# A change to a kernel

A Trainium2 kernel in raw Bass. Each change is traced through the code before it is run; then its result is given, and at the end why.

## The inputs

The reference program's inputs, by name, type and shape:

~~~text
x: float32 [1250, 512]
src: int32 [41250]
dst: int32 [41250]
L0_gnn_W1: float32 [512, 1024]
L0_gnn_att_src1: float32 [8, 128]
L0_gnn_att_dst1: float32 [8, 128]
L0_gnn_b1: float32 [1024]
L0_gnn_W2: float32 [1024, 512]
L0_gnn_att_src2: float32 [8, 64]
L0_gnn_att_dst2: float32 [8, 64]
L0_gnn_b2: float32 [512]
L1_gnn_Wq: float32 [2, 512, 512]
L1_gnn_bq: float32 [2, 512]
L1_gnn_Wk: float32 [2, 512, 512]
L1_gnn_Wv: float32 [2, 512, 512]
L1_gnn_Wo: float32 [2, 512, 512]
L1_gnn_bo: float32 [2, 512]
L1_gnn_W1: float32 [2, 256, 512]
L1_gnn_b1: float32 [2, 256]
L1_gnn_W2: float32 [2, 512, 256]
L1_gnn_b2: float32 [2, 512]
L1_gnn_g1: float32 [2, 512]
L1_gnn_beta1: float32 [2, 512]
L1_gnn_g2: float32 [2, 512]
L1_gnn_beta2: float32 [2, 512]
L1_gnn_ln_g: float32 [512]
L1_gnn_ln_b: float32 [512]
~~~

## The kernel

This version passes the check below. Parts that the changes do not touch are left out, as marked.

~~~python
import itertools
import math
from contextlib import ExitStack, contextmanager
import concourse.bass as bass
from concourse import mybir
ALU = mybir.AluOpType
ACT = mybir.ActivationFunctionType
AX_X = mybir.AxisListType.X
F32 = mybir.dt.float32
F32R = mybir.dt.float32r
F16 = mybir.dt.float16
BF16 = mybir.dt.bfloat16
# ... lines 13 to 20 left out
EXP_LN = "natural_log_exp_and_others"
# ... lines 22 to 50 left out
def wait_item(eng, sem, step, ago=0):
# ... lines 52 to 60 left out
class Kernel:
# ... lines 62 to 70 left out
    def sb(self, name, shape, dt=F32):
        return self.ctx.enter_context(self.nc.sbuf_tensor(name, shape, dt))
    def sem(self, name):
        self.stage_sems.append(self.nc.alloc_semaphore(name))
        return self.stage_sems[-1]
# ... lines 76 to 87 left out
def stage_front(k, ends, x_cols, w, w_turned, atts, x_sb, gat, a_src_rows, log_rows):
    nc, P, T, N, E, H = k.nc, k.P, k.T, k.N, k.E, k.H
    G, R, W, RING, SUMS = k.groups, k.reach, k.span, 40, 3
# ... lines 91 to 95 left out
    K, M = w.shape[0] // 128, w.shape[1]
    CH = M // H
# ... lines 98 to 104 left out
    ROWS = G + 1
# ... lines 106 to 115 left out
    with k.stage("stage_front") as ctx:
        def sb(what, shape, dt=F32):
            return ctx.enter_context(nc.sbuf_tensor(f"{what}_fr", shape, dt))
# ... lines 119 to 122 left out
        x_high = gat.at("x1_high", [128, 2, K, P], F32R, gat.ROWS + 8 * K * M)
# ... lines 124 to 139 left out
        att = sb("att", [CH, 2, H])
# ... lines 141 to 513 left out
def stage_count_all(k):
    nc, P, T, N = k.nc, k.P, k.T, k.N
    name = "count_all"
    R = divisor(k.chunks, 8)
    groups = k.chunks // R
    batches = [(R * b // 3, R * (b + 1) // 3) for b in range(3)]
    with k.stage("stage_count_all") as ctx:
# ... lines 521 to 561 left out
        def _(act):
            act.sem_inc(sums_free, 2)
            def group(t, g):
                done = (t * groups + g) * R
                for b in range(len(batches) + 1):
                    if b < len(batches):
                        lo, hi = batches[b]
                        for r in range(lo, hi):
                            act.activation(distance[:, r], k.node_row[0:P, bass.ds(t * P, P)], ACT.Abs,
                                           bias=k.minus_targets[:, bass.ds(k.pad_left + g * R + r, 1)]).then_inc(distance_done, 1)
# ... lines 572 to 581 left out
            def save(t, slot):
                act.wait_ge(hot_free, (t + 1) * groups * R + R)
                act.copy(k.log_counts[:, t, :], sums(slot, 0, N)).then_inc(sums_free, 1)
# ... lines 585 to 596 left out
def stage_logs(k, log_rows):
    nc, P, T, N = k.nc, k.P, k.T, k.N
    with k.stage("stage_logs") as ctx:
        logs = ctx.enter_context(nc.sbuf_tensor("logs", [P, 2, N], F32))
# ... lines 601 to 617 left out
        def _(sp):
            sp.wait_ge(rows_done, T)
            for t in range(T):
                own = slice(t * P, (t + 1) * P)
                sp.dma_start(log_rows[own, own], plain_diag[:, t]).then_inc(diag_stored, 16)
            sp.wait_ge(diag_stored, 16 * T)
        @block.gpsimd
        def _(pool):
            pool.memset(least[:], LEAST_COUNT).then_inc(least_set, 1)
            pool.sem_inc(tile_done, 2)
            with pool.Fori(0, T // 2) as i:
                for slot in range(2):
                    t = i * 2 + slot
                    pool.wait_ge(tile_done, t + 1)
                    pool.tensor_tensor(loop_counts[:, slot], diag(t), k.ident[0:P, 0:P], ALU.add).then_inc(loops_added, 1)
        @block.scalar
        def _(act):
            act.preload_act_table_set(EXP_LN)
            act.wait_ge(least_set, 1)
            def step(s):
# ... lines 638 to 641 left out
                act.activation(loop_logs[:, s.slot], loop_counts[:, s.slot], ACT.Ln, bias=least[:]).then_inc(logs_ready, 1)
# ... lines 643 to 666 left out
class GatBuffers:
    def __init__(self, k, ctx, hidden):
# ... lines 669 to 675 left out
        places = [nc.sbuf_base + (-nc.sbuf_base) % 32]
        for size in sizes:
            places.append(places[-1] + size)
        ctx.enter_context(nc.sbuf_tensor("gat_room", [128, sum(sizes) // 4], F32))
# ... lines 680 to 692 left out
def stage_gat(k, gat, w2, bias1, atts, bias2, x, a_src_rows, log_rows, turned_w, next_w, next_source):
# ... lines 694 to 699 left out
    K = w2.shape[0] // 128
# ... lines 701 to 703 left out
    A = gat.EARLY
# ... lines 705 to 711 left out
    CH = (gat.hidden // H, w2.shape[1] // H)
    with k.stage("stage_gat") as ctx:
        def sb(what, shape, dt=F32):
            return ctx.enter_context(nc.sbuf_tensor(f"{what}_gat", shape, dt))
# ... lines 716 to 723 left out
        x_high = [gat.at(f"x_high{i}_gat", [128, K, P], F32R, work + i * gat.padded(8 * N) + slot) for i in range(2)]
# ... lines 725 to 744 left out
        max_done, early_exp_done, logs_done, shift_done, added, stats_done, moments_done, spread_done, deviation_done, \
            next_loaded, next_high_done, next_low_done = (
                k.sem(f"{what}_gat") for what in ("max_done", "early_exp_done", "logs_done", "shift_done", "added", "stats_done",
# ... lines 748 to 810 left out
        def _(sp):
# ... lines 812 to 815 left out
            def store_logs(t):
                for a, b in ((0, t * P), ((t + 1) * P, N)):
                    for lo, hi in row_parts(P) if b > a else ():
                        sp.dma_start(log_rows[t * P + lo:t * P + hi, a:b], k.log_counts[lo:hi, t, a:b]).then_inc(logs_stored, 16)
# ... lines 820 to 947 left out
        def _(act):
# ... lines 949 to 953 left out
            def save_turned(u):
# ... lines 955 to 961 left out
                act.copy(probs_t_slot(u).rearrange("p (b c) n -> p b (c n)", c=2), turned(u)).then_inc(probs_saved, 1)
            def save_out(u):
# ... lines 964 to 967 left out
                act.activation(result, out_bank(u), ACT.Copy, scale=inverse[:, column(u)]).then_inc(final_done, 1)
            def copy_out(u):
# ... lines 970 to 973 left out
                act.copy(out_cols[:, pair % 2], cols_bank(pair)).then_inc(out_copied, 1)
# ... lines 975 to 982 left out
            def cut_w(c):
                if c % 2 == 0:
                    act.wait_ge(w_loaded[c // 2], 16)
                act.copy(w_high[:, c], w_rows[:, c]).then_inc(w_high_done, 1)
            def cut_next(c):
                if c == 0:
                    act.wait_ge(next_loaded, 16)
                act.copy(next_w[1][:, c], next_w[0][:, c]).then_inc(next_high_done, 1)
# ... lines 991 to 1015 left out
            def cut_x(t):
                act.wait_ge(y_done, t + 1)
                act.copy(x_high[t % 2][:], y_slots[t % 2][:]).then_inc(x_high_done, 1)
            def save_h(t):
                act.wait_ge(h_summed, t + 1)
                act.copy(h2[:, t], h_bank(t)).then_inc(h_saved, 1)
            def save_src(t):
                act.wait_ge(a_turned, t + 1)
                act.copy(a_src_t[:, own_cols(t)], a_bank(t))
                act.activation(a_low_t[:, own_cols(t)], a_bank(t), ACT.Copy, scale=NEG_SLOPE).then_inc(a_saved, 1)
            def save_spread(j):
# ... lines 1027 to 1029 left out
                act.activation(gat.pair[0:P, 0, 1, a:b], spread_bank(j), ACT.Copy, scale=NEG_SLOPE).then_inc(spread_saved, 1)
# ... lines 1031 to 1082 left out
        def _(dve):
            def ramp(u):
# ... lines 1085 to 1097 left out
                dve.scalar_tensor_tensor(probs[:, u % PROBS], gat.pair[0:P, head % 2, 0], (gat.gap1, gap2)[layer][:, t, head:head + 1],
                                         gat.pair[0:P, head % 2, 1], ALU.add, ALU.max).then_inc(ramp_done, 1)
            def mask(u):
                t = place(u)[2]
                dve.wait_ge(ramp_done, u + 1)
                dve.tensor_tensor_reduce(probs[:, u % PROBS], probs[:, u % PROBS], k.log_counts[:, t],
                                         -1.0, -FLOOR, ALU.add, ALU.min, neg_max[:, column(u)]).then_inc(masked, 1)
            def safe(u):
                dve.wait_ge(exp_done, u + 1)
                dve.tensor_scalar(sums_safe[:, column(u)], sums[:, column(u)], TINY, None, ALU.add).then_inc(sum_safe, 1)
# ... lines 1108 to 1110 left out
            def safe_pair(u):
                both = slice(u % COLUMNS, u % COLUMNS + 2)
                dve.wait_ge(exp_done, u + 2)
                dve.tensor_scalar(sums_safe[:, both], sums[:, both], TINY, None, ALU.add).then_inc(sum_safe, 2)
# ... lines 1115 to 1157 left out
            def shift_early():
# ... lines 1159 to 1161 left out
                dve.tensor_tensor(early_shift[:], early_max[:], early_logs[:], ALU.subtract).then_inc(shift_done, 1)
                dve.wait_ge(shift_done, 1)
# ... lines 1164 to 1169 left out
            def spread_early():
# ... lines 1171 to 1174 left out
                dve.tensor_scalar(early_spread[:], gat.moments[:, :, 1], EPS, None, ALU.add).then_inc(spread_done, 1)
# ... lines 1176 to 1182 left out
            def weigh_atts(t):
# ... lines 1184 to 1188 left out
                for i, (weighed, done) in enumerate(((src_weighed, src_done), (dst_weighed, dst_done))):
                    if t >= 1:
                        dve.wait_ge(done, t)
                    dve.tensor_tensor(h_att[:, i], h2[:, t], att_rows[:, i], ALU.mult).then_inc(weighed, 1)
# ... lines 1193 to 1204 left out
            dve.tensor_scalar(gap2[:], a_all[:, :, 1], 1.0 - NEG_SLOPE, None, ALU.mult).then_inc(gap_done, 1)
            attend(1)
class LayerBuffers:
    def __init__(self, k, ctx, gat, base, hidden):
        nc, P, T, N, D, H = k.nc, k.P, k.T, k.N, k.D, k.H
        C, W, CH = D // 128, 2 * P, D // H
# ... lines 1211 to 1214 left out
        self.k_high, self.k_low = base, base + 4 * C * N
        self.w1 = base + 8 * C * N
        self.wk = gat.HIDDEN
        self.x_high = self.wk + 2 * weight
# ... lines 1219 to 1221 left out
        self.y, self.v_rows = gat.ROWS, gat.ROWS + gat.HALF
# ... lines 1223 to 1231 left out
        ctx.enter_context(nc.sbuf_tensor("layer_room", [128, (self.e + 8 * D - base) // 4], F32))
    def at(self, name, shape, dt, place):
        return self.nc.alloc_sbuf_tensor_at(name, shape, dt, offset=place)
    def halves(self, name, ins, outs, place):
        high = self.at(f"{name}_high", [128, ins, outs], F32R, place)
        low = self.at(f"{name}_low", [128, ins, outs], F32R, place + 4 * ins * outs)
        rows = self.at(f"{name}_rows", [128, ins, outs], F32, place + 4 * ins * outs)
        return rows, high, low
def three_passes(pe, out, x_high, x_low, w_high, w_low, first, last):
    pe.matmul(out, w_high, x_high, start=first, stop=False)
# ... lines 1242 to 1248 stand in the diff
    SCALE = float(CH) ** -0.5
    closing = k.layer == 0
    A = gat.EARLY
    LATE = range(A, T)
    def sb(what, shape, dt=F32):
        return ctx.enter_context(nc.sbuf_tensor(f"{what}_qkv{k.layer}", shape, dt))
    def at(what, shape, dt, place):
        return places.at(f"{what}_qkv{k.layer}", shape, dt, place)
    x_high, x_low = (at(what, [128, 2, C, W], F32R, place) for what, place in (("x_high", places.x_high), ("x_low", places.x_low)))
    q = at("q", [128, C, W], F32, places.q)
    bias, scaled_bias = sb("bias", [128, C]), sb("scaled_bias", [128, C])
    bias_loaded, bias_scaled, high_done, low_done, q_summed, k_summed, v_summed, q_saved, q_high_done, \
        q_low_done, k_high_done, k_low_done, v_saved = (
            k.sem(f"{what}_qkv{k.layer}") for what in ("bias_loaded", "bias_scaled", "high_done", "low_done", "q_summed",
# ... lines 1263 to 1268 stand in the diff
        e = at("e", [P, 2, D], F32, places.e)
        neg_max, sums, shift, logs_of = (sb(what, [P, T]) for what in ("neg_max", "sums", "shift", "logs_of"))
        stats, moments = sb("stats", [P, T - A, 6]), sb("moments", [P, T - A, 2])
        spread, deviation, inverse = (sb(what, [P, T - A]) for what in ("spread", "deviation", "inverse"))
        max_done, exp_done, logs_done, shift_done, added, stats_done, moments_done, spread_done, deviation_done, \
            inverse_done, normed, turned, cols_saved, rows_stored = (
                k.sem(f"{what}_qkv{k.layer}") for what in (
                    "max_done", "exp_done", "logs_done", "shift_done", "added", "stats_done", "moments_done", "spread_done",
# ... lines 1277 to 1292 left out
    def nodes(s):
        return slice(s * W, (s + 1) * W)
    def project_sync(sp):
        for j in range(loaded, 3):
            for c in range(C):
                sp.dma_start(weights[j][0][:, c], sources[j][c * 128:(c + 1) * 128, :]).then_inc(w_loaded[j][c], 16)
            if j == loaded:
                sp.dma_start(bias[:], bq.rearrange("(c p) -> p c", p=128), allow_slow_non_contiguous=True
                             ).then_inc(bias_loaded, 16)
        if loaded == 3:
            sp.dma_start(bias[:], bq.rearrange("(c p) -> p c", p=128), allow_slow_non_contiguous=True
                         ).then_inc(bias_loaded, 16)
        def store_rows(t):
            sp.wait_ge(normed, t + 1)
            for a, b in row_parts(P):
                sp.dma_start(x_rows[t * P + a:t * P + b, :], gat.y[a:b, t, :]).then_inc(rows_stored, 16)
        def load_logs(t):
            for a, b in row_parts(P):
                sp.dma_start(logs[a:b, t], log_rows[t * P + a:t * P + b, :]).then_inc(prefetched, 16)
        if closing:
            for t in range(T):
# ... lines 1314 to 1319 stand in the diff
    def project_tensor(pe):
        def turn(t):
            pe.wait_ge(normed, t + 1)
            if t >= 2:
                pe.wait_ge(cols_saved, t - 1)
            for c in range(C):
                block_t = pe.transpose(turn_bank(t)[:, c * P:(c + 1) * P], gat.y[:, t, c * 128:(c + 1) * 128], k.ident[0:P, 0:P])
            block_t.then_inc(turned, 1)
# ... lines 1328 to 1330 left out
        def by_columns(i, s):
            _, high, low = weights[i]
# ... lines 1333 to 1359 left out
        for s in range(CHUNKS):
            by_columns(0, s)
            if closing and s == 0:
# ... lines 1363 to 1365 left out
            if closing and s == 1:
                turn(4)
                turn(5)
            if closing and s == 2:
# ... lines 1370 to 1373 left out
            if closing and s == 1:
                turn(6)
                turn(7)
        return by_rows
    def project_scalar(act):
        def cut_x(s):
            if s >= 2:
                act.wait_ge(v_summed, s - 1)
# ... lines 1382 to 1389 stand in the diff
            for c in range(C):
                if j >= loaded:
                    act.wait_ge(w_loaded[j][c], 16)
                act.copy(high[:, c], rows[:, c]).then_inc(w_high_done, 1)
        def save_k(s):
            act.wait_ge(k_summed, s + 1)
            act.copy(like_banks(k_high[:, :, nodes(s)]), by_feature(0)).then_inc(k_high_done, 1)
        def save_q(s):
# ... lines 1398 to 1402 left out
            for o in range(C):
                saved = act.activation(q[:, o], product(1, o), ACT.Identity, bias=scaled_bias[:, o:o + 1], scale=SCALE)
            saved.then_inc(q_saved, 1)
            act.wait_ge(q_saved, s + 1)
            act.copy(q_chunks[s][:, 0], q[:]).then_inc(q_high_done, 1)
        def save_last_v(t):
            act.wait_ge(v_summed, CHUNKS + t)
            act.copy(v_rows[:, T - 2 + t, :], v_bank(CHUNKS - 1, t)).then_inc(v_saved, 1)
# ... lines 1411 to 1415 left out
        def save_cols(t):
            act.wait_ge(turned, t + 1)
            act.copy(x[:, :, t * P:(t + 1) * P], turn_bank(t).rearrange("p (c n) -> p c n", n=P)).then_inc(cols_saved, 1)
# ... lines 1419 to 1430 left out
        if closing:
# ... lines 1432 to 1441 left out
            act.preload_act_table_set("sqrt_and_others")
# ... lines 1443 to 1446 left out
            act.preload_act_table_set(EXP_LN)
# ... lines 1448 to 1452 left out
            save_cols(6)
            save_cols(7)
            cut_x(3)
            save_k(2)
            save_q(2)
            save_cols(8)
            save_cols(9)
# ... lines 1460 to 1470 stand in the diff
                if s + 2 < CHUNKS:
                    cut_x(s + 2)
                save_v(s)
        for s in range(CHUNKS - 2, CHUNKS):
            save_k(s)
            save_q(s)
            if s < CHUNKS - 1:
# ... lines 1478 to 1485 stand in the diff
            if s > 0:
                dve.wait_ge(high_done, (s + 1) * C)
                dve.tensor_tensor(x_low[:, s % 2], x[:, :, nodes(s)], x_high[:, s % 2].bitcast(F32), ALU.subtract
                                  ).then_inc(low_done, C)
        def lower_w(j):
            rows, high, low = weights[j]
            for c in range(C):
                dve.wait_ge(w_high_done, (j - ready) * C + c + 1)
                dve.tensor_tensor(low[:, c], rows[:, c], high[:, c].bitcast(F32), ALU.subtract).then_inc(w_low_done, 1)
        def scale_bias():
            dve.wait_ge(bias_loaded, 16)
            dve.tensor_scalar(scaled_bias[:], bias[:], SCALE, None, ALU.mult).then_inc(bias_scaled, 1)
        def cut_k(s):
            dve.wait_ge(k_high_done, s + 1)
            dve.tensor_tensor(like_banks(k_low[:, :, nodes(s)]), by_feature(0), like_banks(k_high[:, :, nodes(s)].bitcast(F32)),
# ... lines 1501 to 1506 left out
        def add(t):
            dve.scalar_tensor_tensor(gat.y[:, t], gat.g[:, t], shift[:, t:t + 1], gat.y[:, t], ALU.add, ALU.add).then_inc(added, 1)
# ... lines 1509 to 1511 left out
        def measure_late():
            dve.wait_ge(logs_done, 1)
            dve.wait_ge(max_done, len(LATE))
            dve.tensor_tensor(shift[:, A:T], neg_max[:, A:T], logs_of[:, A:T], ALU.subtract).then_inc(shift_done, 1)
            dve.wait_ge(shift_done, 1)
# ... lines 1517 to 1525 left out
            dve.tensor_scalar(spread[:], moments[:, :, 1], EPS, None, ALU.add).then_inc(spread_done, 1)
# ... lines 1527 to 1530 left out
        def normalise(t):
            if t < A:
                mean, scale = gat.moments[:, t, 0:1], gat.inverse[:, t:t + 1]
            else:
                mean, scale = moments[:, t - A, 0:1], inverse[:, t - A:t - A + 1]
            dve.tensor_scalar(gat.y[:, t], gat.y[:, t], mean, scale, ALU.subtract, ALU.mult).then_inc(normed, 1)
        if closing:
# ... lines 1538 to 1553 left out
            invert()
            for t in LATE:
                normalise(t)
            cut_k(1)
            lower_x(2)
            cut_q(1)
            lower_x(3)
            cut_k(2)
# ... lines 1562 to 1572 stand in the diff
                lower_x(s + 2)
        for s in range(CHUNKS - 2, CHUNKS):
            cut_k(s)
            cut_q(s)
    return project_sync, project_tensor, project_scalar, project_vector
def attend_parts(k, ctx, places, q_chunks, k_high, k_low, v_rows, logs, log_rows, weights, sources, att, x_rows, ln_b, x_biased):
    nc, P, T, N, D, H = k.nc, k.P, k.T, k.N, k.D, k.H
    CH = D // H
    W = 2 * P
    UNITS, CHUNKS = T * H, T // 2
# ... lines 1583 to 1592 left out
    def sb(what, shape, dt=F32):
        return ctx.enter_context(nc.sbuf_tensor(f"{what}_att{k.layer}", shape, dt))
# ... lines 1595 to 1637 left out
    def attend_sync(sp):
        def load_logs(t):
            sp.wait_ge(masked, (t - KEPT + 1) * H)
            for a, b in row_parts(P):
                sp.dma_start(logs[a:b, t % KEPT], log_rows[t * P + a:t * P + b, :]).then_inc(logs_loaded[t % KEPT], 16)
        def load_x(i):
            for half in range(2):
                cols = slice(half * D // 2, (half + 1) * D // 2)
                sp.wait_ge(x_stored, 32 * (2 * i + half))
                for a, b in row_parts(P):
                    sp.dma_start(x_tile[a:b], x_rows[i * P + a:i * P + b, cols]).then_inc(x_loaded, 16)
                sp.wait_ge(x_added, 2 * i + half + 1)
                for a, b in row_parts(P):
                    sp.dma_start(x_biased[i * P + a:i * P + b, cols], x_tile[a:b]).then_inc(x_stored, 16)
        for r in range(T // 2):
# ... lines 1653 to 1659 left out
            if r == CHUNKS - 1:
                sp.wait_ge(scored, r * PER_CHUNK)
                sp.dma_start(weights[-1][0][:], sources[-1]).then_inc(last_rows_loaded, 16)
# ... lines 1663 to 1669 left out
    def attend_gpsimd(pool):
        if biased:
            pool.wait_ge(bias_loaded, 16)
        for i in range(2 * T if biased else 0):
            cols = slice(i % 2 * D // 2, (i % 2 + 1) * D // 2)
            pool.wait_ge(x_loaded, 32 * (i + 1))
            pool.tensor_tensor(x_tile[:], x_tile[:], bias_rows[:, cols], ALU.add).then_inc(x_added, 1)
# ... lines 1677 to 1739 left out
    def attend_scalar(act, save_last_v):
        def exponential(u):
            act.wait_ge(masked, u + 1)
            act.activation(probs[:, u % SLOTS], probs[:, u % SLOTS], ACT.Exp, scale=-1.0,
                           bias=neg_max[:, column(u)], accum_out=sums[:, column(u)]).then_inc(exp_done, 1)
        def save_turned(u):
            if u >= TURNED:
                act.wait_ge(summed, (u - TURNED) // 2 + 1)
            for j, (lo, hi) in enumerate(CUTS):
                act.wait_ge(piece_turned, u * PIECES + j + 1)
                act.copy(probs_t[:, u % TURNED, lo:hi].rearrange("p c n -> p (c n)"), turned(u, j)).then_inc(piece_saved, 1)
        def save_att(p):
# ... lines 1752 to 1755 left out
            act.copy(att[:, p % PER_TILE, t * P:(t + 1) * P], out_bank(p)).then_inc(att_saved, 1)
        def cut_w(i):
            rows, high, _, a, b = cuts[i]
            if i == 0:
                act.wait_ge(rows_loaded, 16 * (len(weights) - 1))
            if i == len(cuts) - late:
                act.wait_ge(last_rows_loaded, 16)
            act.copy(high[:, a:b], rows[:, a:b]).then_inc(w_high_done, 1)
# ... lines 1764 to 1780 left out
    def attend_vector(dve):
        def mask(u):
# ... lines 1783 to 1790 left out
            dve.tensor_tensor_reduce(probs[:, u % SLOTS], scores(u % 2), logs[:, t % KEPT],
                                     -1.0, -FLOOR, ALU.add, ALU.min, neg_max[:, column(u)]).then_inc(masked, 1)
        def safe(u):
            dve.wait_ge(exp_done, u + 1)
            dve.tensor_scalar(sums_safe[:, column(u)], sums[:, column(u)], TINY, None, ALU.add).then_inc(sum_safe, 1)
# ... lines 1796 to 1814 left out
def stage_project_attend(k, places, projected, attended):
    with k.stage(f"stage_project_attend{k.layer}") as ctx:
        project_sync, project_tensor, project_scalar, project_vector = project_parts(k, ctx, places, *projected)
        attend_sync, attend_tensor, attend_scalar, attend_vector, attend_gpsimd = attend_parts(k, ctx, places, *attended)
# ... lines 1819 to 1825 left out
            attend_tensor(pe, project_tensor(pe))
        @block.scalar
        def _(act):
            attend_scalar(act, project_scalar(act))
        @block.vector
        def _(dve):
            project_vector(dve)
            attend_vector(dve)
# ... lines 1834 to 1841 stand in the diff
    with k.stage("stage_tail") as ctx:
        def sb(what, shape, dt=F32):
            return ctx.enter_context(nc.sbuf_tensor(f"{what}_tl{k.layer}", shape, dt))
        def at(what, shape, dt, place):
            return places.at(f"{what}_tl{k.layer}", shape, dt, place)
        wo, w1, w2 = ((high, low) for _, high, low in weights)
        in_high, in_low = (at(f"in_{half}", [128, 2, C, W], F32R, places.in_high + 8 * C * W * i) for i, half in enumerate(("high", "low")))
        f_place = places.in_high + 16 * C * W
        f = at("f", [128, F, W], F32, f_place + 16 * F * W)
        f_high, f_low = (at(f"f_{half}", [128, 2, F, W], F32R, f_place + 8 * F * W * i) for i, half in enumerate(("high", "low")))
        next_loaded = [k.sem(f"next_loaded{j}_tl{k.layer}") for j in range(len(next_weights))]
# ... lines 1853 to 1858 left out
        scale, shift = k.norm_scale, k.norm_shift
        closing = not next_weights
        if closing:
            k.x1 = at("x1", [P, T, D], F32, places.wq)
# ... lines 1863 to 1875 left out
        def nodes(s):
            return slice(s % CHUNKS * W, (s % CHUNKS + 1) * W)
# ... lines 1878 to 1887 left out
        def _(sp):
            sp.dma_start(bias_o[:], bo.rearrange("(c p) -> p c", p=128), allow_slow_non_contiguous=True).then_inc(bias_loaded, 16)
            for i in range(CHUNKS):
                sp.dma_start(y[:, :, nodes(i)], x_cols.rearrange("(c p) n -> p c n", p=128)[:, :, nodes(i)]).then_inc(x_loaded[i], 16)
# ... lines 1892 to 1899 left out
            if closing:
                sp.dma_start(k.ln_gain[:], ln_g.rearrange("(o d) -> o d", o=1).to_broadcast([128, D])).then_inc(k.ln_gain_loaded, 16)
                for i in range(CHUNKS):
                    for a, b in row_parts(P):
                        sp.dma_start(k.x1[a:b, 2 * i:2 * i + 2],
                                     x_biased.rearrange("(t p) d -> p t d", p=P)[a:b, 2 * i:2 * i + 2]).then_inc(k.x1_loaded[i], 16)
# ... lines 1906 to 1957 left out
        def _(act):
            def cut(s):
# ... lines 1960 to 1968 left out
                for c in range(C if s == 0 else 0):
                    act.copy(in_high[:, 0, c], source[:, c, nodes(0)]).then_inc(high_done, 1)
                if s > 0:
                    act.copy(in_high[:, s % 2], source[:, :, nodes(s)]).then_inc(high_done, C)
            def cut_normed(c):
# ... lines 1974 to 1977 left out
                act.copy(in_high[:, CHUNKS % 2, c], y[:, c, nodes(0)]).then_inc(high_done, 1)
            def begin_second():
                deviate_half(0)
                act.wait_ge(summed, (CHUNKS - 1) * C)
                act.wait_ge(shift_done, 1)
                for c in range(C // 2):
                    act.activation(y[:, c, nodes(0)], y[:, c, nodes(0)], ACT.Identity, bias=shift[:, 0, c:c + 1],
                                   scale=scale[:, 0, c:c + 1]).then_inc(own_normed, 1)
# ... lines 1986 to 1995 left out
            def bend(s):
# ... lines 1997 to 2000 left out
                for c in range(F):
                    saved = act.activation(f[:, c], hidden(s, c), ACT.Relu, bias=bias1[:, c:c + 1])
# ... lines 2003 to 2006 left out
                act.copy(f_high[:, s % 2], f[:]).then_inc(f_high_done, 1)
            def cut_next(c):
                rows, high, _ = next_weights[0]
                if c == 0:
                    act.wait_ge(next_loaded[0], 16)
                act.copy(high[:, c], rows[:, c]).then_inc(next_high_done, 1)
            cut(0)
            cut(1)
            act.preload_act_table_set("sqrt_and_others")
            for s in range(2, CHUNKS):
                cut(s)
            for c in range(C if next_weights else 0):
                cut_next(c)
            begin_second()
            for s in range(CHUNKS, 2 * CHUNKS):
                if s + 1 < 2 * CHUNKS:
# ... lines 2023 to 2032 stand in the diff
            for s in range(CHUNKS + 1, 2 * CHUNKS):
                for c in range(C):
                    if s == CHUNKS + 1 and c == C // 2:
                        pool.wait_ge(shift_done, 2)
                    made = pool.tensor_scalar(y[:, c, nodes(s)], y[:, c, nodes(s)], scale[:, 0, c:c + 1], shift[:, 0, c:c + 1],
                                              ALU.mult, ALU.add)
                made.then_inc(normed, 1)
        @block.vector
        def _(dve):
            def cut(s):
                source = att if s < CHUNKS else y
                for c in range(C if s == 0 else 0):
                    dve.wait_ge(high_done, c + 1)
                    dve.tensor_tensor(in_low[:, 0, c], source[:, c, nodes(0)], in_high[:, 0, c].bitcast(F32), ALU.subtract
                                      ).then_inc(low_done, 1)
                if s > 0:
                    dve.wait_ge(high_done, (s + 1) * C)
                    dve.tensor_tensor(in_low[:, s % 2], source[:, :, nodes(s)], in_high[:, s % 2].bitcast(F32), ALU.subtract
                                      ).then_inc(low_done, C)
            def add(s, c, bias):
# ... lines 2053 to 2056 left out
                dve.scalar_tensor_tensor(cols, result(c), bias[:, c:c + 1], cols, ALU.add, ALU.add).then_inc(added, 1)
            def measure(s, c):
                dve.wait_ge(added, s * C + c + 1)
                dve.bn_stats(stats[:, s // CHUNKS, c, s % CHUNKS, :], y[:, c, nodes(s)]).then_inc(measured, 1)
# ... lines 2061 to 2066 left out
            def lower_normed(c):
                dve.wait_ge(high_done, CHUNKS * C + c + 1)
                dve.tensor_tensor(in_low[:, CHUNKS % 2, c], y[:, c, nodes(0)], in_high[:, CHUNKS % 2, c].bitcast(F32), ALU.subtract
                                  ).then_inc(low_done, 1)
            def spread_half(h):
# ... lines 2072 to 2076 left out
                dve.tensor_scalar(spread[:, 0, half(h)], moments[:, 0, half(h), 1], EPS, None, ALU.add).then_inc(spread_done, 1)
            def shift_half(h):
# ... lines 2079 to 2083 left out
                dve.tensor_tensor(scale[:, 0, half(h)], inverse[:, 0, half(h)], gain[:, 0, half(h)], ALU.mult).then_inc(scale_done, 1)
                dve.wait_ge(scale_done, h + 1)
                dve.tensor_tensor(moved[:, 0, half(h)], moments[:, 0, half(h), 0], scale[:, 0, half(h)], ALU.mult).then_inc(moved_done, 1)
                dve.wait_ge(moved_done, h + 1)
                dve.tensor_tensor(shift[:, 0, half(h)], beta[:, 0, half(h)], moved[:, 0, half(h)], ALU.subtract).then_inc(shift_done, 1)
            def gather_first_norm():
# ... lines 2090 to 2104 left out
                dve.wait_ge(shift_done, 2)
                for c in (2, 3):
                    dve.tensor_scalar(y[:, c, nodes(0)], y[:, c, nodes(0)], scale[:, 0, c:c + 1], shift[:, 0, c:c + 1],
                                      ALU.mult, ALU.add).then_inc(first_normed, 1)
                lower_normed(2)
                lower_normed(3)
            def last_norm():
# ... lines 2112 to 2116 left out
                dve.tensor_scalar(spread[:, 1], moments[:, 1, :, 1], EPS, None, ALU.add).then_inc(spread_done, 1)
# ... lines 2118 to 2120 left out
                dve.tensor_tensor(scale[:, 1], inverse[:, 1], gain[:, 1], ALU.mult).then_inc(scale_done, 1)
                dve.wait_ge(scale_done, 3)
                dve.tensor_tensor(moved[:, 1], moments[:, 1, :, 0], scale[:, 1], ALU.mult).then_inc(moved_done, 1)
                dve.wait_ge(moved_done, 3)
                dve.tensor_tensor(shift[:, 1], beta[:, 1], moved[:, 1], ALU.subtract).then_inc(shift_done, 1)
                dve.wait_ge(shift_done, 3)
# ... lines 2127 to 2136 left out
            for s in range(CHUNKS - 1):
# ... lines 2138 to 2140 left out
                elif next_weights and s == CHUNKS - 2:
# ... lines 2142 to 2144 left out
            for s in range(CHUNKS, 2 * CHUNKS):
                lower_f(s)
                if s + 2 < 2 * CHUNKS:
                    cut(s + 2)
                if s > CHUNKS:
                    gather(s - 1, bias2)
                if next_weights and s < CHUNKS + C - 1:
# ... lines 2152 to 2159 stand in the diff
    W = 2 * P
    GROUPS = T // 2
    RING = 8
    with k.stage("stage_final") as ctx:
        def sb(what, shape, dt=F32):
            return ctx.enter_context(nc.sbuf_tensor(f"{what}_fin", shape, dt))
        z, x1, g = sb("z", [P, T, D]), k.x1, k.ln_gain[0:P]
# ... lines 2167 to 2184 left out
        def nodes(i):
            return slice(i * W, (i + 1) * W)
# ... lines 2187 to 2207 left out
        def _(act):
            def scale_cols(i):
                for c in range(0 if i else C // 2, C):
                    act.activation(cols[:, c, nodes(i)], y[:, c, nodes(i)], ACT.Identity, bias=k.norm_shift[:, 1, c:c + 1],
                                   scale=k.norm_scale[:, 1, c:c + 1]).then_inc(scaled, 1)
# ... lines 2213 to 2233 left out
        def _(dve):
# ... lines 2235 to 2269 left out
            def centres(i):
                invert(1, i)
                dve.wait_ge(inverse_done[1], i + 1)
                dve.scalar_tensor_tensor(centre[:, 2 * i:2 * i + 2], moments[:, 1, 2 * i:2 * i + 2, 0], -1.0,
                                         pair(inverse, 1, i), ALU.mult, ALU.mult).then_inc(centred, 1)
            done = {"stats": 0, "moments": 0}
            for c in range(C // 2):
                dve.tensor_scalar(cols[:, c, nodes(0)], y[:, c, nodes(0)], k.norm_scale[:, 1, c:c + 1],
                                  k.norm_shift[:, 1, c:c + 1], ALU.mult, ALU.add).then_inc(scaled_first, 1)
# ... lines 2279 to 2286 left out
def build(nc, **a):
    src, dst, x = a["src"], a["dst"], a["x"]
    k = Kernel(nc, x, src)
    P, T, N, D, H = k.P, k.T, k.N, k.D, k.H
    with k.ctx:
# ... lines 2292 to 2300 left out
        feature_cols = k.sb("feature_cols", [128, D // 128, N])
# ... lines 2302 to 2305 left out
        log_rows = k.dram("log_rows", [N, N])
        x_rows = k.dram("x_rows", [N, D])
        x_cols = k.dram("x_cols", [D, N])
        x_biased = k.dram("x_biased", [N, D])
        with ExitStack() as gat_ctx:
            gat = GatBuffers(k, gat_ctx, hidden)
            with ExitStack() as edge_ctx:
# ... lines 2313 to 2323 left out
                k.minus_targets = edge_ctx.enter_context(nc.sbuf_tensor("minus_targets", [P, k.chunk_cols], F32))
# ... lines 2325 to 2329 left out
                with nc.If(found < k.E):
# ... lines 2331 to 2334 left out
                    stage_logs(k, log_rows)
            w = {name: a[f"L1_gnn_{name}"] for name in ("Wq", "Wk", "Wv", "Wo", "W1", "W2", "bq", "bo", "b1", "b2",
                                                        "g1", "beta1", "g2", "beta2")}
# ... lines 2338 to 2340 left out
            stage_gat(k, gat, a["L0_gnn_W2"], a["L0_gnn_b1"], (a["L0_gnn_att_src2"], a["L0_gnn_att_dst2"]), a["L0_gnn_b2"],
                      a["x"], a_src_rows, log_rows, feature_place, next_w, w["Wk"][0].rearrange("(c p) o -> p c o", p=128))
        logs_ctx.close()
        C = D // 128
        F = w["b1"].shape[1] // 128
        layers = w["Wq"].shape[0]
        k.norm_scale, k.norm_shift = k.sb("norm_scale", [128, 2, D // 128]), k.sb("norm_shift", [128, 2, D // 128])
        with ExitStack() as ctx:
# ... lines 2349 to 2354 stand in the diff
                k_high, k_low = (places.at(f"k_{half}{layer}", [128, C, N], F32R, place)
                                 for half, place in (("high", places.k_high), ("low", places.k_low)))
                v_rows = places.at(f"v_rows{layer}", [P, T, D], F32, places.v_rows)
                y = places.at(f"logs_or_y{layer}", [128, C, N], F32, places.y)
                logs = y[0:P]
                q_chunks = [places.at(f"q_chunk{i}_{layer}", [128, 2, C, 2 * P], F32R, place) for i, place in enumerate(places.q_chunks)]
                weights = [places.halves(f"{name}{layer}", ins, outs, place) for name, ins, outs, place in (
                    ("wo", C, D, places.wo), ("w1", C, F * 128, places.w1), ("w2", F, D, places.w2))]
# ... lines 2363 to 2375 stand in the diff
        "Wq", "bq", "Wk", "Wv", "Wo", "bo", "W1", "b1", "W2", "b2", "g1", "beta1", "g2", "beta2", "ln_g", "ln_b"))
TURNED = tuple(f"L1_gnn_{name}" for name in ("Wq", "Wk", "Wv", "Wo", "W1", "W2"))
def kernel(**inputs):
    import numpy as np
    import concourse.bacc as bacc
    from concourse.bass_utils import run_bass_kernel_spmd
    nc = bacc.Bacc("TRN2", target_bir_lowering=False, num_devices=1)
    arrays, args = {}, {}
# ... lines 2384 to 2390 left out
    places = divisor(inputs["x"].shape[0])
    for name, array in (("ends_by_place", np.stack([np.asarray(inputs[v]).reshape(-1, places).T for v in ("src", "dst")], 1)),
# ... lines 2393 to 2403 left out
~~~

## The check

Each version is built for the chip and then run in the instruction-level simulator with its race detector on. The run must end, and the outputs must be finite and agree with the reference within bounds. A version can fail by a data race, a semaphore race, a deadlock, NaN or inf, wrong values, a read of memory that it has not written, or a refusal by the build. The simulator fills memory that was never written with NaN and refuses most reads of bytes that still belong to an earlier tile.

## Change 1, to the kernel above

~~~diff
--- before.py
+++ after.py
@@ -1242,7 +1242,7 @@
     pe.matmul(out, w_high, x_low, start=False, stop=False)
     return pe.matmul(out, w_low, x_high, start=False, stop=last)
 def project_parts(k, ctx, places, x, x_cols, sources, weights, ready, loaded, bq, q_chunks, k_high, k_low, v_rows, logs, log_rows,
-              gat, x_rows):
+              gat, x_rows, last_y):
     nc, P, T, N, D, H = k.nc, k.P, k.T, k.N, k.D, k.H
     C, CH = D // 128, D // H
     W, CHUNKS = 2 * P, T // 2
@@ -1263,6 +1263,7 @@
                                               "k_summed", "v_summed", "q_saved", "q_high_done", "q_low_done",
                                               "k_high_done", "k_low_done", "v_saved"))
     x_stored, prefetched = k.sem(f"x_stored_qkv{k.layer}"), k.sem(f"prefetched_qkv{k.layer}")
+    x_normed = k.sem(f"x_normed_qkv{k.layer}")
     w_loaded = [[k.sem(f"w_loaded{j}_{c}_qkv{k.layer}") for c in range(C)] for j in range(3)]
     w_high_done, w_low_done = k.sem(f"w_high_done_qkv{k.layer}"), k.sem(f"w_low_done_qkv{k.layer}")
     if closing:
@@ -1314,6 +1315,9 @@
                 store_rows(t)
             sp.wait_ge(cols_saved, T)
             sp.wait_ge(rows_stored, 32 * T)
+        else:
+            sp.wait_ge(x_normed, C * CHUNKS)
+            sp.wait_ge(high_done, C)
         for t in range(4):
             load_logs(t)
         sp.dma_start(x_cols.rearrange("(c p) n -> p c n", p=128), x[:]).then_inc(x_stored, 16)
@@ -1382,8 +1386,14 @@
             if closing:
                 act.wait_ge(cols_saved, 2 * s + 2)
             for c in range(C if s == 0 else 0):
-                act.copy(x_high[:, 0, c], x[:, c, nodes(0)]).then_inc(high_done, 1)
+                if closing:
+                    act.copy(x_high[:, 0, c], x[:, c, nodes(0)]).then_inc(high_done, 1)
+                else:
+                    act.activation(x_high[:, 0, c], last_y[:, c, nodes(0)], ACT.Identity, bias=k.norm_shift[:, 1, c:c + 1],
+                                   scale=k.norm_scale[:, 1, c:c + 1]).then_inc(high_done, 1)
             if s > 0:
+                if not closing:
+                    act.wait_ge(x_normed, (s + 1) * C)
                 act.copy(x_high[:, s % 2], x[:, :, nodes(s)]).then_inc(high_done, C)
         def cut_w(j):
             rows, high, _ = weights[j]
@@ -1460,11 +1470,11 @@
             cut_x(4)
             save_v(2)
         else:
-            act.preload_act_table_set(EXP_LN)
             cut_x(0)
             for j in range(ready, 3):
                 cut_w(j)
             cut_x(1)
+            act.preload_act_table_set(EXP_LN)
             for s in range(CHUNKS - 2):
                 save_k(s)
                 save_q(s)
@@ -1478,8 +1488,14 @@
                 save_v(s)
         return save_last_v
     def project_vector(dve):
+        def norm_x(s):
+            for c in range(C):
+                dve.tensor_scalar(x[:, c, nodes(s)], last_y[:, c, nodes(s)], k.norm_scale[:, 1, c:c + 1],
+                                  k.norm_shift[:, 1, c:c + 1], ALU.mult, ALU.add).then_inc(x_normed, 1)
         def lower_x(s):
             for c in range(C if s == 0 else 0):
+                if not closing:
+                    dve.wait_ge(x_normed, c + 1)
                 dve.wait_ge(high_done, c + 1)
                 dve.tensor_tensor(x_low[:, 0, c], x[:, c, nodes(0)], x_high[:, 0, c].bitcast(F32), ALU.subtract
                                   ).then_inc(low_done, 1)
@@ -1562,11 +1578,15 @@
             cut_q(2)
             lower_x(4)
         else:
+            norm_x(0)
             lower_x(0)
+            norm_x(1)
             scale_bias()
             for j in range(ready, 3):
                 lower_w(j)
             lower_x(1)
+            for s in range(2, CHUNKS):
+                norm_x(s)
             for s in range(CHUNKS - 2):
                 cut_k(s)
                 cut_q(s)
@@ -1834,8 +1854,7 @@
         @block.gpsimd
         def _(pool):
             attend_gpsimd(pool)
-def stage_tail(k, places, att, x_cols, weights, bo, b1, b2, norms, y, out, next_weights, next_sources, x_biased,
-               ln_g):
+def stage_tail(k, places, att, x_cols, weights, bo, b1, b2, norms, y, next_weights, next_sources, x_biased, ln_g):
     nc, P, T, N, D = k.nc, k.P, k.T, k.N, k.D
     C, F = D // 128, b1.shape[0] // 128
     W, CHUNKS = 2 * P, T // 2
@@ -2023,10 +2042,6 @@
                     cut(s + 1)
                 bend(s)
             deviate_last()
-            if not closing:
-                act.wait_ge(shift_done, 3)
-            for c in range(C // 2, 0 if closing else C):
-                act.activation(out[:, c], y[:, c], ACT.Identity, bias=shift[:, 1, c:c + 1], scale=scale[:, 1, c:c + 1])
         @block.gpsimd
         def _(pool):
             pool.wait_ge(shift_done, 1)
@@ -2152,8 +2167,6 @@
                     lower_next(s - CHUNKS + 1)
             gather(2 * CHUNKS - 1, bias2)
             last_norm()
-            for c in range(0 if closing else C // 2):
-                dve.tensor_scalar(out[:, c], y[:, c], scale[:, 1, c:c + 1], shift[:, 1, c:c + 1], ALU.mult, ALU.add)
 def stage_final(k, cols, y, out):
     nc, P, T, N, D = k.nc, k.P, k.T, k.N, k.D
     C = D // 128
@@ -2349,6 +2362,7 @@
             places = LayerBuffers(k, ctx, gat, nc.sbuf_base + (-nc.sbuf_base) % 32, F * 128)
             inputs = [[next_w if (layer, name) == (0, "wk") else places.halves(f"{name}{layer}", C, D, place)
                        for name, place in (("wk", places.wk), ("wq", places.wq), ("wv", places.wv))] for layer in range(layers)]
+            last_y = None
             for layer in range(layers):
                 k.layer = layer
                 sources = [[w[name][i] for name in ("Wk", "Wq", "Wv")] for i in range(layer, min(layer + 2, layers))]
@@ -2363,13 +2377,14 @@
                 stage_project_attend(
                     k, places,
                     (feature_cols, x_cols, sources[0], inputs[layer], 1, 3 if layer else 1, w["bq"][layer], q_chunks,
-                     k_high, k_low, v_rows, logs, log_rows, gat, x_rows),
+                     k_high, k_low, v_rows, logs, log_rows, gat, x_rows, last_y),
                     (q_chunks, k_high, k_low, v_rows, logs, log_rows, weights,
                      [w[name][layer].rearrange("(c p) o -> p c o", p=128) for name in ("Wo", "W1", "W2")],
                      feature_cols, x_rows, a["L1_gnn_ln_b"], x_biased))
                 stage_tail(k, places, feature_cols, x_cols, weights, w["bo"][layer], w["b1"][layer], w["b2"][layer],
-                           ((w["g1"][layer], w["beta1"][layer]), (w["g2"][layer], w["beta2"][layer])), y, feature_cols,
+                           ((w["g1"][layer], w["beta1"][layer]), (w["g2"][layer], w["beta2"][layer])), y,
                            inputs[layer + 1] if layer + 1 < layers else (), sources[-1], x_biased, a["L1_gnn_ln_g"])
+                last_y = y
         stage_final(k, feature_cols, y, a["out"])
 INPUTS = ("x", "src", "dst") + tuple(f"L0_gnn_{name}" for name in (
     "W1", "att_src1", "att_dst1", "b1", "W2", "att_src2", "att_dst2", "b2")) + tuple(f"L1_gnn_{name}" for name in (
~~~

### Trace

1. The diff, hunk by hunk.
- `project_parts` gains the argument `last_y`.
- New semaphore `x_normed`.
- `project_sync`, non-closing: waits `x_normed >= C*CHUNKS` and `high_done >= C` before `load_logs` and the store of `x`.
- `cut_x`, non-closing: chunk 0 is an Identity activation from `last_y` into `x_high[:, 0, c]` (F32R). Chunks s > 0 wait for `x_normed >= (s+1)*C`.
- `preload_act_table_set(EXP_LN)` moves behind `cut_x(1)`.
- New `norm_x(s)` on VectorE writes `x[:, c, nodes(s)]` from `last_y`. `lower_x(0)` waits on `x_normed`.
- VectorE order: `norm_x(0)`, `lower_x(0)`, `norm_x(1)`, and so on, with `norm_x(2..)` after `lower_x(1)`.
- `stage_tail` loses `out` and both final normalising loops, together with `act.wait_ge(shift_done, 3)`.
- `build` passes the previous layer's `y` as `last_y`.

2. Sizes. `save_cols(9)` and `cut_x(4)` give T = 10 and CHUNKS = 5. `for c in (2, 3)` as the second half gives C = 4. So `x_normed` ends at 20. The new path runs only for layer >= 1, where `closing = k.layer == 0` is false. In layer 0 `last_y` is None and no closing branch names it.

3. Who writes `last_y`, and under which name? Layer 0's tail loads `y` from `x_cols` and updates it in `add`. The tensor is `logs_or_y0`, allocated at `places.y`. Layer 1 creates `y = places.at(f"logs_or_y{layer}", ...)` at the same offset before its stage starts. Is `last_y` then a read of bytes owned by another tensor? The last writes to those bytes came through `logs_or_y0`, and `last_y` is exactly that handle, because `last_y = y` is set at the end of the trip. The first write under `logs_or_y1` is `load_logs`, treated in step 4. Reader and last writer carry the same name.

4. The overwrite of `last_y` by `load_logs`. `logs = y[0:P]` covers the same bytes, and `for t in range(4): load_logs(t)` fills `logs[a:b, t]` for all four C slices. The readers of `last_y` are 20 `tensor_scalar` instructions in `norm_x` and 4 activations in `cut_x(0)`. Every VectorE read increments `x_normed` on its own instruction, so 20 is reached only when all have completed. The four ScalarE reads each increment `high_done` by 1. Could another increment fill the count of 4? The next one is `cut_x(1)`, adding 4 on the same engine. The Trainium skill, "PSUM — Partial Sum Buffer", states that the ScalarE and VectorE queues are strict FIFO and that an increment attached to an engine instruction fires at its completion. Values 1, 2, 3, 4 therefore belong to c = 0..3. Both waits stand in front of the first load, which closes the write-after-read.

5. Does another buffer of this stage overlap `places.y`? `self.y, self.v_rows = gat.ROWS, gat.ROWS + gat.HALF` places `v_rows` apart, and `logs` of the same shape is already live beside `v_rows` during attention. The placements of `q`, `q_chunks` and `e` are left out. Whatever they are, `logs` was filled at the start of this stage before the change, so a projection buffer inside those bytes would have destroyed the log rows that `mask` reads later.

6. Writes of `x` against its readers.
- `lower_x(0)`: for c = 0 waits `x_normed >= 1`, for c = 3 `>= 4`. This is the semaphore that a same-engine read-after-write needs.
- `cut_x(1)` waits for 8, `cut_x(2)` for 12, `cut_x(4)` for 20. Each matches the end of `norm_x(s)`.
- `lower_x(s)` for s > 0 has no wait on `x_normed`, but waits `high_done >= (s+1)*C`. That value comes from the copy in `cut_x(s)`, which itself waited for `x_normed >= (s+1)*C`. The order is carried through ScalarE.
- The store `x_cols <- x[:]` comes after the wait for 20.
Earlier readers of `feature_cols`, as `att` in the tail, belong to the previous stage. The body of `k.stage` is left out.

7. Deadlock, run by hand. VectorE issues `norm_x(0)` with no wait (1..4). ScalarE issues `cut_x(0)` with no wait (`high_done` 1..4). `lower_x(0)` passes, then `norm_x(1)` brings 8. ScalarE runs `cut_w(1)`, `cut_w(2)`; with `loaded = 3` they wait on no load. `scale_bias` needs `bias_loaded`, and the bias DMA under `if loaded == 3` is issued before the new SyncE waits. `lower_w` follows `w_high_done`. `cut_x(1)` finds 8 and raises `high_done` to 8, so `lower_x(1)` passes. `norm_x(2..4)` then run unconditionally to 20, releasing SyncE and `cut_x(2..4)`. No VectorE instruction before that point depends on `prefetched` or `x_stored`. TensorE depends on `low_done` as before. The chain has no cycle.

8. Semaphore waits on `x_normed`. One engine increments it, by 1 each time, in order. The wait values 1..4, 8, 12, 16, 20 are each reached by one specific instruction. SyncE's wait for `high_done >= 4` is the same value that `lower_x(0)` uses at c = 3. One semaphore more per projection stage is small against the 256 on the core, of which some are reserved; the running total is left out.

9. Values. Before, `x_high[:, 0]` was the F32R copy of `x`. Now ScalarE computes `fma(y, scale, shift)` and writes F32R, while VectorE computes `x` by multiply then add. The two may differ in the last fp32 bit before rounding. `x_low = x - x_high.bitcast(F32)` takes up that difference, so high plus low still represents `x`. The scale and shift are `k.norm_scale[:, 1]` and `k.norm_shift[:, 1]`, the tensors bound as `scale, shift` in the tail and written in `last_norm`. Layer 1's tail overwrites them only in the next stage. The residual `x_cols` holds the normalised `x`, as before.

10. Operand legality. ScalarE already writes this F32R tensor by `act.copy`. The new instruction is an SBUF-to-SBUF Identity with two `[128, 1]` fp32 pointer operands, the form of `scale_cols` in `stage_final`. `norm_x` has one SBUF tensor input and two fp32 pointer scalars, all starting at partition 0, with output and input in separate tensors. Whether the builder restricts F32R outputs by function, the Trainium skill does not say.

11. The activation table. `cut_x(0)` now runs before the preload, with the sqrt set last loaded in the tail. The Trainium skill, "ScalarE: Activation LUTs", states that copy and identity are in every set, so the warning about a function missing from the active set does not bite. `EXP_LN` is still loaded before the first `ACT.Exp` in `attend_scalar`.

12. The removed tail code. The dropped `act.wait_ge(shift_done, 3)` guarded only the removed activations. `dve.wait_ge(shift_done, 3)` remains in `last_norm`, so the final `shift` write is still observed in its stage. The removed instructions incremented nothing, so no wait loses its increment. In the last layer both loops ran zero times, leaving `stage_final` untouched. The new reads of `y`, scale and shift cross a stage boundary in the same way as `stage_final`'s reads of them, and rest on the stage's closing barrier, whose lines are left out.

13. Weighing. The printed lines show no fault that is certain. The riskiest new access is the read of `last_y` from bytes that `load_logs` overwrites under another name; `sp.wait_ge(x_normed, C * CHUNKS)` and `sp.wait_ge(high_done, C)` close it. The remaining risks are the ownership check on the aliased tensor and a builder rule on the F32R activation, neither supported by a printed line. The version is expected to pass.

Verdict before the run: it passes the check (chance of passing: 85 in 100).

### Result

The version passed the check. It also gave the right result on a Trainium2 chip.

## Why change 1 passed

A near version read memory that it had not written, or went out of bounds:

~~~text
RuntimeError: Attempt to read data for sbuf tensor logs_or_y1_16953 (id: 176) accessed memory that's potentially conflicting with
  - logs_or_y0_10452 (line 1234, 
~~~

From that version to this one:

~~~diff
--- before.py
+++ after.py
@@ -2363,4 +2363,5 @@
             inputs = [[next_w if (layer, name) == (0, "wk") else places.halves(f"{name}{layer}", C, D, place)
                        for name, place in (("wk", places.wk), ("wq", places.wq), ("wv", places.wv))] for layer in range(layers)]
+            last_y = None
             for layer in range(layers):
                 k.layer = layer
@@ -2377,5 +2378,5 @@
                     k, places,
                     (feature_cols, x_cols, sources[0], inputs[layer], 1, 3 if layer else 1, w["bq"][layer], q_chunks,
-                     k_high, k_low, v_rows, logs, log_rows, gat, x_rows, y),
+                     k_high, k_low, v_rows, logs, log_rows, gat, x_rows, last_y),
                     (q_chunks, k_high, k_low, v_rows, logs, log_rows, weights,
                      [w[name][layer].rearrange("(c p) o -> p c o", p=128) for name in ("Wo", "W1", "W2")],
@@ -2384,4 +2385,5 @@
                            ((w["g1"][layer], w["beta1"][layer]), (w["g2"][layer], w["beta2"][layer])), y,
                            inputs[layer + 1] if layer + 1 < layers else (), sources[-1], x_biased, a["L1_gnn_ln_g"])
+                last_y = y
         stage_final(k, feature_cols, y, a["out"])
 INPUTS = ("x", "src", "dst") + tuple(f"L0_gnn_{name}" for name in (
~~~

The change moves the last normalisation of a layer into the next projection stage, which now reads the previous layer's result from `places.y`. The two layers' tensors share those bytes: `places.at(f"logs_or_y{layer}", [128, C, N], F32, places.y)` makes one name per layer. The rule comes from the simulator's message: most reads through one tensor of bytes that still belong to another are refused.

The near version passed the current `y`, so in layer 1 `norm_x` or `cut_x(0)` (likely; the message names tensors, not the instruction) read `logs_or_y1` before its first write, while the bytes were owned by `logs_or_y0`. Those are the two names in the message. `last_y = y` at the end of the trip hands over the handle that layer 0's tail wrote through, so reader and last writer agree. Offset, shape and dtype are equal under both names, so the near version would likely have addressed the same bytes on a chip (not run).

The real hazard is `load_logs` overwriting those bytes through `logs = y[0:P]`. `sp.wait_ge(x_normed, C * CHUNKS)` covers the 20 VectorE reads and `sp.wait_ge(high_done, C)` the 4 ScalarE reads, each increment being attached to the reading instruction.

The trace in hindsight. Step 3 decided it by asking under which name the bytes of `last_y` were last written; the near version's message shows the refusal for the other name. Step 4 closed the overwrite by `load_logs` with the counts 20 and 4. The result settles two open doubts: the ownership check accepts `last_y`, and the build accepts an Identity activation into the F32R `x_high`, which was also right on the chip. Step 2 inferred T = 10 from call arguments and C = 4 from the loop `for c in (2, 3)`. Step 5 rested on left-out placements, and steps 6 and 12 on the left-out body of `k.stage`.

To carry over. When a read moves into a later stage and its bytes are allocated under several names at one offset, check that it uses the handle that last wrote them. Check also that the first write under the new name waits for every engine that still reads the old one.
